# Gated delta-rule attention layer with convolution and a LoRA-expert feed-forward part

A Trainium2 kernel in raw Bass, and a series of changes to it. Each change is traced through the code, then its result is given.

The kernel runs in phases: layer norm and routing, a feed-forward loop of `NCH` = 4 trips, a projection and convolution loop of `NPC` = 8 trips, a recurrence of 32 supersteps in `NSUP // 2` = 16 trips of two, and a gated output projection. PE does the matmuls and transposes into eight PSUM banks, ACT and DVE evacuate and combine them, and SP moves staged tiles to DRAM and back. One SBUF tensor, `arena`, holds the tiles of all phases, so tiles of a later phase lie over words that an earlier phase used. Data hazards between instructions, those on one engine included, are ordered by explicit semaphores, whose awaited counts inside the loops are computed from the trip or superstep number.

## The inputs

The reference program's inputs, by name, type and shape:

~~~text
L0_attn_x: float32 [4, 512, 256]
L0_attn_Wq: float32 [2048, 256]
L0_attn_Wk: float32 [2048, 256]
L0_attn_Wv: float32 [2048, 256]
L0_attn_Wa: float32 [2048, 256]
L0_attn_ba: float32 [2048]
L0_attn_Wb: float32 [16, 256]
L0_attn_bb: float32 [16]
L0_attn_conv_q_w: float32 [2048, 1, 4]
L0_attn_conv_q_b: float32 [2048]
L0_attn_conv_k_w: float32 [2048, 1, 4]
L0_attn_conv_k_b: float32 [2048]
L0_attn_conv_v_w: float32 [2048, 1, 4]
L0_attn_conv_v_b: float32 [2048]
L0_attn_Wg: float32 [2048, 256]
L0_attn_ln_g: float32 [128]
L0_attn_ln_b: float32 [128]
L0_attn_Wo: float32 [256, 2048]
L0_ffn_W_router: float32 [256, 8]
L0_ffn_W_gate: float32 [256, 688]
L0_ffn_W_up: float32 [256, 688]
L0_ffn_W_down: float32 [688, 256]
L0_ffn_sA_gate: float32 [256, 8]
L0_ffn_sB_gate: float32 [8, 688]
L0_ffn_sA_up: float32 [256, 8]
L0_ffn_sB_up: float32 [8, 688]
L0_ffn_sA_down: float32 [688, 8]
L0_ffn_sB_down: float32 [8, 256]
L0_ffn_A_gate: float32 [8, 256, 8]
L0_ffn_B_gate: float32 [8, 8, 688]
L0_ffn_A_up: float32 [8, 256, 8]
L0_ffn_B_up: float32 [8, 8, 688]
L0_ffn_A_down: float32 [8, 688, 8]
L0_ffn_B_down: float32 [8, 8, 256]
L0_ffn_expert_bias: float32 [8]
~~~

## The kernel

This version passes the check below. Parts that the changes do not touch are left out, as marked.

~~~python
from contextlib import ExitStack
import concourse.bass as bass
from concourse import mybir
F32 = mybir.dt.float32
ALU = mybir.AluOpType
ACT = mybir.ActivationFunctionType
AX = mybir.AxisListType
B, T, D, H, DH = 4, 512, 256, 16, 128
NP = B * H
NT = B * T
KC = 4
E, R, DFF = 8, 8, 688
C = 16
BL = 4
NB = C // BL
NSUP = T // C
HALO = (KC - 1) * B
NI = 2 * C
LR = E * R + R
NF = (DFF + 127) // 128
FW = (DFF + NF - 1) // NF
FT = [min(FW, DFF - FW * f) for f in range(NF)]
NX = NT // 128
CH = 512
NCH = NT // CH
OFF = [0, 7, 12, 15]
K_SCALE = float(DH) ** -0.5
HALF = NP // 2
PC = 256
NPC = NT // PC
PT_ = PC // B
PSC = PT_ // C
OSC = CH // B // C
# ... lines 34 to 40 left out
NSMALL = WR0 + 2 * E
PIECES = []
# ... lines 43 to 46 left out
NPIECE = [len(x) for x in PIECES]
NXP = 4
NWK = 2 * sum(NPIECE) + 2 * NXP
WK0 = [2 * sum(NPIECE[:m]) for m in range(NB)]
NR = 16
SLOTS = [list(range(0, 5)), list(range(5, 10)), list(range(10, 14)), list(range(14, 18))]
ADD_AT = [[(0, 0), (1, 0), (1, 1), (2, 1), (3, 2)], [(0, 1), (1, 1), (2, 0), (2, 1), (3, 2)],
          [(0, 1), (1, 1), (2, 1), (3, 2)], [(0, 1), (1, 1), (2, 1), (3, 2)]]
NQ = 3 * H // 4
JOBS, FIRST, EXTRA = [], [], []
# ... lines 57 to 62 left out
NJ = len(JOBS)
WSLOT = {"q": 0, "k": 1, "v": 2, "a": 3}
TAPS = KC - 1
def build(nc, x_tm, wqT, wkT, wvT, waT, wgT, woT, small, w_gate, w_up, w_down, a_gate, b_gate,
          a_up, b_up, a_down, b_down, out):
    def dram(name, shape):
        return nc.dram_tensor(name, shape, F32, kind="Internal").ap()
# ... lines 70 to 75 left out
    with ExitStack() as ctx:
        def sb(name, shape):
            return ctx.enter_context(nc.sbuf_tensor(name, shape, F32))
        def sem(name):
            return ctx.enter_context(nc.semaphore(name))
        XNT = sb("XNT", [128, 2, HALO + NT])
        SM = sb("SM", [128, NSMALL])
        ident = sb("ident", [128, 128])
        ones = sb("ones", [128, 128])
        maskG = sb("maskG", [128, HALF])
        maskKT = sb("maskKT", [128, 2])
        mask8 = sb("mask8", [128, 8])
        eps = sb("eps", [128, 1])
        NARENA = 48256
        arena = sb("arena", [128, NARENA])
        CW = SM[:, CW0:CW0 + 3 * KC * H].rearrange("p (x i h) -> p x i h", x=3, i=KC)
        CB = SM[:, CB0:CB0 + 3 * H].rearrange("p (x h) -> p x h", x=3)
        BA = SM[:, BA0:BA0 + H]
        BB = SM[:, BB0:BB0 + H]
        LNG, LNB = SM[:, LN0:LN0 + 1], SM[:, LN0 + 1:LN0 + 2]
        WB = SM[:, WB0:WB0 + 2 * H].rearrange("p (c h) -> p c h", c=2)
        EB = SM[:, EB0:EB0 + E]
        WR = SM[:, WR0:WR0 + 2 * E].rearrange("p (c e) -> p c e", c=2)
        pos = [0]
        def take(n):
            pos[0] += n
            assert pos[0] <= NARENA
            return arena[:, pos[0] - n:pos[0]]
        W4 = take(4 * 2 * H * DH).rearrange("p (x c n) -> p x c n", x=4, c=2)
        after_w4 = pos[0]
        KQST = take(PSC * NI * NP)
        KRST = take(PSC * C * NP)
        BVST = take(PSC * C * NP)
        AST = take(PSC * C * NP)
        BETA = take(PSC * C * NP)
        PRE = take(2 * 4 * (HALO + PC)).rearrange("p (s h n) -> p s h n", s=2, h=4)
        ACC = take(3 * 4 * PC).rearrange("p (s h n) -> p s h n", s=3, h=4)
        SIG = take(2 * 4 * PC).rearrange("p (s h n) -> p s h n", s=2, h=4)
        def by_head(tile, h, nh=1, te=1, e=0):
            v = tile.rearrange("p (t e g b h) -> p e g h t b", e=te, g=2, b=B, h=8)[:, e, h // 8]
            return v[:, h % 8:h % 8 + nh]
        pos[0] = 0
        S = take(NP * DH).rearrange("v (p k) -> v p k", p=NP)
        Sr = S.rearrange("v (u a r e) k -> v u r a e k", u=4, a=2, r=4)
        Xf = [take(NI * NP)]
        take(4 * 8 * DH)
        KTBf = [take(2048)]
        assert pos[0] <= after_w4
        KQf = [take(NI * NP) for _ in range(2)]
        KRf = [take(C * NP) for _ in range(2)]
        BVf = [take(C * NP)]
        Af = [take(C * NP)]
        assert pos[0] <= after_w4 + PSC * NI * NP
        BVf.append(take(C * NP))
        Af.append(take(C * NP))
        assert pos[0] <= after_w4 + PSC * (NI + C) * NP
        STR = take(2 * 4 * DH).rearrange("k (s a e v) -> k s a e v", s=2, a=2, e=2)
        Xf.append(take(NI * NP))
        KTBf.insert(0, take(2048))
        X = [x.rearrange("v (i p) -> v i p", p=NP) for x in Xf]
        KTB = [x.rearrange("r (s e k) -> r s e k", s=8, e=2) for x in KTBf]
        KQ = [x.rearrange("k (i p) -> k i p", p=NP) for x in KQf]
        KR = [x.rearrange("k (a t p) -> k a t p", a=2, p=HALF) for x in KRf]
        BV = [x.rearrange("v (t p) -> v t p", p=NP) for x in BVf]
        A = [x.rearrange("v (t p) -> v t p", p=NP) for x in Af]
        W = take(C * NP).rearrange("v (a t p) -> v a t p", a=2, p=HALF)
        PR = take(16 * NP).rearrange("k (i p) -> k i p", p=NP)
        GBD = take(2 * 24 * HALF).rearrange("r (a i p) -> r a i p", a=2, i=24)
        G2 = take(8 * NI * 8).rearrange("r (s i p) -> r s i p", s=8, p=8)
        PPf = take(C * NP)
        PP = PPf.rearrange("v (p t) -> v p t", t=C)
        WHT = PPf[:, 0:256]
        TT = PPf[:, 256:256 + 7 * NP].rearrange("v (a i p) -> v a i p", a=2, i=7)
        KP = take(C * NP).rearrange("k (p t) -> k p t", t=C)
        PTf = take(8 * DH)
        PT = PTf.rearrange("r (s v) -> r s v", s=8)
        OT = take(C * NP)
        SFX = [take(NB * 3 * NP).rearrange("v (m j p) -> v m j p", m=NB, j=3) for _ in range(2)]
        ABL = [take(NB * NP).rearrange("v (m p) -> v m p", m=NB) for _ in range(2)]
        ASF = [take(NB * NP).rearrange("v (m p) -> v m p", m=NB) for _ in range(2)]
        ACH = [take(NP) for _ in range(2)]
        WGT = take(2 * H * DH).rearrange("p (c n) -> p c n", c=2)
        wgt_at = pos[0] - 2 * H * DH
        pos[0] = 0
        WO = take(H * D).rearrange("p (h d) -> p h d", h=H)
        OC = take(OSC * C * NP)
        GATE = take(H * CH).rearrange("p (h n) -> p h n", h=H)
        BASEC = take(4 * D).rearrange("p (q d) -> p q d", q=4)
        SQO = take(2 * CH).rearrange("p (s n) -> p s n", s=2)
        STD = take(2 * CH).rearrange("p (s n) -> p s n", s=2)
        RSTD = take(2 * CH).rearrange("p (s n) -> p s n", s=2)
        NRM = take(2 * CH).rearrange("p (s n) -> p s n", s=2)
        AFF = take(2 * CH).rearrange("p (s n) -> p s n", s=2)
        Z = take(2 * CH).rearrange("p (s n) -> p s n", s=2)
        YT = take(2 * CH).rearrange("p (c n) -> p c n", c=2)
# ... lines 171 to 173 left out
        XIN = take(NX * D).rearrange("p (n d) -> p n d", n=NX)
        XNf = take(NX * D)
        XN = XNf.rearrange("p (n d) -> p n d", n=NX)
        GT = XNf[:, 0:NX * 64].rearrange("p (n a b) -> p n a b", n=NX, a=E)
        EQ = XNf[:, 1024:1024 + NX * 64].rearrange("p (n a b) -> p n a b", n=NX, a=E)
        WEXP = XNf[:, 2048:2048 + NX * LR].rearrange("p (n l) -> p n l", n=NX)
        HID = XNf[:, 0:NF * CH].rearrange("p (f t) -> p f t", f=NF)
        WG = take(2 * DFF).rearrange("p (c f) -> p c f", c=2)
        WU = take(2 * DFF).rearrange("p (c f) -> p c f", c=2)
        WD = take(NF * D).rearrange("p (f d) -> p f d", f=NF)
        BG = take(DFF)
        BU = take(DFF)
        AD = take(NF * LR).rearrange("p (f l) -> p f l", f=NF)
        AG = take(2 * LR).rearrange("p (c l) -> p c l", c=2)
        AU = take(2 * LR).rearrange("p (c l) -> p c l", c=2)
        BD = take(D)
        WT = take(NT)
        XAG = take(CH)
        XAU = take(CH)
        SG = take(2 * CH).rearrange("p (s t) -> p s t", s=2)
        SQ = SG.rearrange("p s t -> p (s t)")
        HAD = take(CH)
        BASE = take(2 * D).rearrange("p (s d) -> p s d", s=2)
        ST8 = take(8 * NX).rearrange("p (k n) -> p k n", k=8)
        SC = take(NX * E).rearrange("p (n e) -> p n e", n=NX)
        BI = take(NX * E).rearrange("p (n e) -> p n e", n=NX)
        RK = take(NX * E).rearrange("p (n e) -> p n e", n=NX)
        tri = take(E * E).rearrange("p (e f) -> p e f", e=E)
        PS = ctx.enter_context(nc.psum_tensor("PS", [128, 8 * 512], F32))
        def bank(i, n=512, k=1):
            return PS[:, 512 * i:512 * i + n * k]
# ... lines 205 to 221 left out
        zeros, sfx = sem("zeros"), sem("suffix_products")
        up_psum, s_updated, s_scaled = sem("up_psum"), sem("s_updated"), sem("s_scaled")
        st_psum, st_ready, ro_psum, x_ready = sem("st_psum"), sem("st_ready"), sem("ro_psum"), sem("x_ready")
        prod_ready, bcast_psum = sem("prod_ready"), sem("bcast_psum")
        wk_full, wk_free = sem("work_full"), sem("work_free")
        w_ready, x_decayed, wg_ready, x_step = sem("w_ready"), sem("x_decayed"), sem("wg_ready"), sem("x_step")
        what_ready, x_blk = sem("what_ready"), sem("x_block_decayed")
        wht_psum, wht_ready = sem("wht_psum"), sem("wht_ready")
        kp_ready, kt_psum, kt_ready = sem("kp_ready"), sem("kt_psum"), sem("kt_ready")
        p_ready, pt_psum, pt_ready = sem("p_ready"), sem("pt_psum"), sem("pt_ready")
        o_ready, o_stored = sem("o_ready"), sem("o_stored")
        ld_last, ld_wo, oc_in, centre_ready = sem("ld_last"), sem("ld_wo"), sem("oc_in"), sem("centre_ready")
        gate_psum, gate_raw, gate_ready, base_in = sem("gate_psum"), sem("gate_raw"), sem("gate_ready"), sem("base_in")
        cen_psum, squared, var_psum, std = sem("cen_psum"), sem("squared"), sem("var_psum"), sem("std")
        rstd, normed, affine, gated = sem("rstd"), sem("normed"), sem("affine"), sem("gated")
        y_step, y_ready, yt_psum, fin, out_stored = sem("y_step"), sem("y_ready"), sem("yt_psum"), sem("out_tile"), sem("out_stored")
        block = ctx.enter_context(nc.Block())
        x_v = x_tm.rearrange("(n p) d -> p n d", p=128)
        @block.sync
        def _(sp):
# ... lines 242 to 264 left out
            def store_chunk(c, which):
                for dst, tile, staged, count, stored in (
                        (kq_d, KQST, silu_done, c * NQ + 2 * NQ // 3 + 3, kq_stored),
                        (kr_d, KRST, kr_staged, c * (NQ // 3) + NQ // 3, kr_stored),
                        (bv_d, BVST, silu_done, c * NQ + NQ + 3, bv_stored),
                        (a_d, AST, job_free, c * NJ + NJ + 8, a_stored))[which]:
                    sp.wait_ge(staged, count)
                    sp.dma_start(dst[bass.ds(c * PSC, PSC)].rearrange("s k x -> k s x"),
                                 tile.rearrange("k (s x) -> k s x", s=PSC)).then_inc(stored, 16)
            with sp.Fori(0, NPC - 1) as c:
                store_chunk(c, slice(0, 4))
            store_chunk(NPC - 1, slice(0, 2))
            def load(n, c):
                for dst, src in ((KQf, kq_d), (KRf, kr_d), (BVf, bv_d), (Af, a_d)):
                    s = src[n] if isinstance(n, int) else src[bass.ds(n, 1)].rearrange("s k x -> k (s x)")
                    sp.dma_start(dst[c], s).then_inc(in_ready[c], 16)
            def store_outputs(n):
                sp.wait_ge(o_ready, n + 2)
                sp.dma_start(o_d[bass.ds(n, 1)].rearrange("s v x -> v (s x)"), OT).then_inc(o_stored, 16)
# ... lines 284 to 339 left out
        def _(act):
# ... lines 341 to 365 left out
            for _ in range(8):
                nc.scalar.nop().then_inc(job_free, 1)
            with act.Fori(0, NPC) as c:
                def job(g):
# ... lines 370 to 384 left out
                def sigmoid(x):
                    act.wait_ge(tap_add, (c * NQ + x + 1) * (4 * TAPS))
                    nc.scalar.activation(SIG[:, x % 2], ACC[:, x % 3], ACT.Sigmoid).then_inc(sig_ready, 1)
                def stage_keys(x):
                    act.wait_ge(k_scaled, c * (NQ // 3) + x - NQ // 3 + 1)
                    if x == NQ // 3:
                        act.wait_ge(kr_stored, c * 16 + 16)
                    for h in range(4):
                        hh = 4 * (x - NQ // 3) + h
                        ins = nc.scalar.copy(KRST.rearrange("k (s g t b h) -> k g h s t b", s=PSC, g=2, b=B, h=8)[:, hh // 8, hh % 8],
                                             ACC[:, x % 3, h, :].rearrange("k (s t b) -> k s t b", s=PSC, b=B))
                    ins.then_inc(kr_staged, 1)
                for x in range(NQ):
                    act.wait_ge(silu_done, c * NQ + x + 1)
                    if NQ // 3 <= x - 3 < 2 * NQ // 3:
                        act.wait_ge(kr_staged, c * (NQ // 3) + x - 3 - NQ // 3 + 1)
                    for h in range(4):
                        job(FIRST[x] + h)
                    if x == 0:
                        act.wait_ge(silu_done, c * NQ + 3)
                    if x == NQ // 3:
                        act.wait_ge(a_stored, c * 16 + 16)
                    for g in EXTRA[x]:
                        job(g)
                    if x > 0:
                        sigmoid(x - 1)
                    if NQ // 3 <= x - 2 < 2 * NQ // 3:
                        stage_keys(x - 2)
                sigmoid(NQ - 1)
            act.wait_ge(zeros, 6)
            nc.scalar.nop().then_inc(o_ready, 1)
            with act.Fori(0, NSUP // 2) as i:
                for c in range(2):
                    n = i * 2 + c
                    d = 1 - c
                    def copies(k):
                        j = k - 2
                        if 0 <= j < NR:
                            u, r = divmod(j, 4)
                            act.wait_ge(ro_psum, n * NR + j + 1)
                            for e in range(2):
# ... lines 426 to 434 left out
                    def decay(k):
                        if k < NR:
                            u, r = divmod(k, 4)
                            act.wait_ge(s_updated, n * NR + k + 1)
                            for a in range(2):
                                for e in range(2):
                                    p = 16 * u + 8 * a + 2 * r + e
                                    ins = nc.scalar.mul(S[:, p, :], S[:, p, :], ACH[c][:, p:p + 1])
                            ins.then_inc(s_scaled, 1)
# ... lines 444 to 453 left out
                        if m < 2:
                            act.wait_ge(kt_psum, n * 2 + m + 1)
                            for s in range(4):
                                for e in range(2):
                                    ins = nc.scalar.mul(KTB[c][:, 4 * m + s, e, :], bank(0)[:, DH * s:DH * (s + 1)], maskKT[:, e:e + 1])
                            ins.then_inc(kt_ready, 1)
                    for k in range(2):
                        act.wait_ge(pt_psum, n * 2 + k + 1)
                        nc.scalar.copy(PT[:, 4 * k:4 * k + 4, :], bank(7 * k).rearrange("r (s v) -> r s v", s=4)).then_inc(pt_ready, 1)
                    act.wait_ge(x_step, n * C + C)
                    act.wait_ge(o_stored, n * 16 + 16)
                    nc.scalar.copy(OT.rearrange("v (t p) -> v t p", p=NP), X[c].rearrange("v (t e) p -> v e t p", e=2)[:, 1]).then_inc(o_ready, 1)
            act.wait_ge(o_stored, 16 * NSUP + 16)
            for h in range(H):
                act.wait_ge(gate_psum, h + 1)
                nc.scalar.copy(GATE[:, h, :], bank(h % 4)).then_inc(gate_raw, 1)
            def gate_sigmoid(q, count):
                act.wait_ge(gate_raw, count)
                g = GATE[:, 4 * q:4 * q + 4, :]
                nc.scalar.activation(g, g, ACT.Sigmoid).then_inc(gate_ready, 1)
            def project_out(c, more):
                for h in range(H + 4 if more else H + 2):
# ... lines 476 to 478 left out
                    if 0 <= h - 1 < H:
                        act.wait_ge(var_psum, c * H + h)
                        nc.scalar.activation(STD[:, (h - 1) % 2, :], bank(4 + (h - 1) % 2), ACT.Sqrt, bias=eps[:, 0:1], scale=1.0 / DH).then_inc(std, 1)
                    if 0 <= h - 2 < H:
                        act.wait_ge(normed, c * H + h - 1)
# ... lines 484 to 504 left out
        def _(dve):
            tt = nc.vector.tensor_tensor
            for c in range(4):
                cs = slice(4 * c, 4 * c + 4)
                dve.wait_ge(ld_x[c], 16)
                nc.vector.tensor_reduce(ST8[:, 0, cs], XIN[:, cs, :], AX.X, ALU.add).then_inc(ln_step, 1)
                dve.wait_ge(ln_step, 5 * c + 1)
                nc.vector.tensor_scalar(ST8[:, 3, cs], ST8[:, 0, cs], -1.0 / D, None, ALU.mult).then_inc(ln_step, 1)
                dve.wait_ge(ln_step, 5 * c + 2)
                tt(XN[:, cs, :], XIN[:, cs, :], ST8[:, 3, cs].unsqueeze(2).to_broadcast([128, 4, D]), ALU.add).then_inc(ln_step, 1)
                dve.wait_ge(ln_step, 5 * c + 3)
                tt(SQ.rearrange("p (n d) -> p n d", n=4), XN[:, cs, :], XN[:, cs, :], ALU.mult).then_inc(ln_step, 1)
                dve.wait_ge(ln_step, 5 * c + 4)
                nc.vector.tensor_reduce(ST8[:, 1, cs], SQ.rearrange("p (n d) -> p n d", n=4), AX.X, ALU.add).then_inc(ln_var, 1)
                dve.wait_ge(ln_std, c + 1)
                nc.vector.reciprocal(ST8[:, 4, cs], ST8[:, 2, cs]).then_inc(ln_step, 1)
                dve.wait_ge(ln_step, 5 * c + 5)
                tt(XN[:, cs, :], XN[:, cs, :], ST8[:, 4, cs].unsqueeze(2).to_broadcast([128, 4, D]), ALU.mult).then_inc(xn_ready, 1)
            dve.wait_ge(consts, 7)
            nc.vector.tensor_reduce(maskG[:, :], ident[:, :].rearrange("r (j p) -> r p j", p=HALF), AX.X, ALU.add).then_inc(masks, 1)
            nc.vector.tensor_reduce(mask8[:, :], ident[:, :].rearrange("r (p t) -> r p t", p=8), AX.X, ALU.add).then_inc(masks, 1)
            nc.vector.tensor_reduce(maskKT[:, :], ident[:, :].rearrange("r (g e i) -> r e g i", g=4, e=2), AX.XY, ALU.add).then_inc(masks, 1)
            dve.wait_ge(ld_small, 16)
            dve.wait_ge(scores, 1)
            steps = [0]
            def link(ins):
                ins.then_inc(rt_step, 1)
                steps[0] += 1
                dve.wait_ge(rt_step, steps[0])
            link(tt(BI[:, :, :], SC[:, :, :], EB.unsqueeze(1).to_broadcast([128, NX, E]), ALU.add))
            other = BI.unsqueeze(2).to_broadcast([128, NX, E, E])
# ... lines 536 to 553 left out
            dve.wait_ge(wT_ready, 4)
            nc.vector.nop().then_inc(had_ready, 1)
            with dve.Fori(0, NCH) as c:
                wt = WT[0:LR, bass.ds(c * CH, CH)]
# ... lines 558 to 568 left out
                for q in range(4):
                    dve.wait_ge(ffn_psum, c * 4 + q + 1)
                    dve.wait_ge(base_stored[q % 2], c * 32 + 16 * (q // 2) + 16)
                    tt(BASE[:, q % 2, :], bank(6 + q % 2, D), XIN[:, bass.ds(c * 4 + q, 1), :].rearrange("p a d -> p (a d)"), ALU.add).then_inc(base_ready, 1)
            for _ in range(3):
                nc.vector.nop().then_inc(silu_done, 1)
            with dve.Fori(0, NPC) as c:
                def conv(x):
                    kind = JOBS[FIRST[x]][0]
                    w = "qkv".index(kind)
                    dve.wait_ge(job_free, c * NJ + 8 + FIRST[x] + 4)
                    for i in range(TAPS):
                        for h in range(4):
                            hh = 4 * (x % (NQ // 3)) + h
                            if i > 0:
                                dve.wait_ge(tap_add, (c * NQ + x) * (4 * TAPS) + 4 * (i - 1) + h + 1)
                            acc = ACC[:, x % 3, h, :]
                            nc.vector.scalar_tensor_tensor(acc, PRE[:, x % 2, h, B * i:B * i + PC], CW[:, w, i, hh:hh + 1], acc, ALU.mult, ALU.add).then_inc(tap_add, 1)
                def finish(x):
                    kind, h0, _ = JOBS[FIRST[x]]
                    acc, sig = ACC[:, x % 3], SIG[:, x % 2]
                    acc_t = acc.rearrange("p h (t b) -> p h t b", b=B)
                    dve.wait_ge(sig_ready, c * NQ + x + 1)
                    if kind == "q":
                        if x == 0:
                            dve.wait_ge(kq_stored, c * 16 + 16)
                        tt(by_head(KQST, h0, 4, 2, 1), acc_t, sig.rearrange("p h (t b) -> p h t b", b=B), ALU.mult).then_inc(silu_done, 1)
                    elif kind == "k":
                        nc.vector.scalar_tensor_tensor(acc, sig, K_SCALE, acc, ALU.mult, ALU.mult).then_inc(k_scaled, 1)
                        dve.wait_ge(k_scaled, c * (NQ // 3) + x - NQ // 3 + 1)
                        tt(by_head(KQST, h0, 4, 2, 0), acc_t, by_head(BETA, h0, 4), ALU.mult).then_inc(silu_done, 1)
                    else:
                        tt(acc, acc, sig, ALU.mult).then_inc(v_silu, 1)
                        dve.wait_ge(v_silu, c * (NQ // 3) + x - 2 * NQ // 3 + 1)
                        if x == 2 * NQ // 3:
                            dve.wait_ge(bv_stored, c * 16 + 16)
                        tt(by_head(BVST, h0, 4), acc_t, by_head(BETA, h0, 4), ALU.mult).then_inc(silu_done, 1)
                for x in range(NQ):
                    conv(x)
# ... lines 608 to 610 left out
            def decays(base, c):
                A4 = Af[c].rearrange("v (m j p) -> v m j p", m=NB, j=BL)
                nc.vector.tensor_copy(SFX[c][:, :, 2, :], A4[:, :, 3, :]).then_inc(sfx, 1)
                tt(SFX[c][:, :, 1, :], A4[:, :, 2, :], A4[:, :, 3, :], ALU.mult).then_inc(sfx, 1)
                dve.wait_ge(sfx, base + 2)
                tt(SFX[c][:, :, 0, :], A4[:, :, 1, :], SFX[c][:, :, 1, :], ALU.mult).then_inc(sfx, 1)
                dve.wait_ge(sfx, base + 3)
                tt(ABL[c], A4[:, :, 0, :], SFX[c][:, :, 0, :], ALU.mult).then_inc(sfx, 1)
                dve.wait_ge(sfx, base + 4)
                nc.vector.tensor_copy(ASF[c][:, 2, :], ABL[c][:, 3, :]).then_inc(sfx, 1)
                tt(ASF[c][:, 1, :], ABL[c][:, 2, :], ABL[c][:, 3, :], ALU.mult).then_inc(sfx, 1)
                dve.wait_ge(sfx, base + 6)
                tt(ASF[c][:, 0, :], ABL[c][:, 1, :], ASF[c][:, 1, :], ALU.mult).then_inc(sfx, 1)
                dve.wait_ge(sfx, base + 7)
                tt(ACH[c], ABL[c][:, 0, :], ASF[c][:, 0, :], ALU.mult).then_inc(sfx, 1)
            def prods(m, j, c):
                t = BL * m + j
                e, hi = 2 * t + 1, 2 * BL * (m + 1)
                tt(PR[:, OFF[j]:OFF[j] + hi - e, :].rearrange("k i (a p) -> k a i p", a=2), KQ[c][:, e:hi, :].rearrange("k i (a p) -> k a i p", a=2),
                   KR[c][:, :, t, :].unsqueeze(2).to_broadcast([128, 2, hi - e, HALF]), ALU.mult).then_inc(prod_ready, 1)
            dve.wait_ge(job_full, NPC * NJ)
            dve.wait_ge(silu_done, NPC * NQ + 3)
            for tile in (PTf, KTBf[1], Xf[0]):
                nc.vector.memset(tile, 0.0).then_inc(zeros, 1)
            dve.wait_ge(bv_stored, 16 * NPC + 16)
            dve.wait_ge(a_stored, 16 * NPC + 16)
            dve.wait_ge(in_ready[0], 64)
            for c in range(2):
                nc.vector.memset(ASF[c][:, NB - 1, :], 1.0).then_inc(zeros, 1)
            dve.wait_ge(zeros, 6)
            decays(0, 0)
            for j in range(BL):
                prods(0, j, 0)
            with dve.Fori(0, NSUP // 2) as i:
                for c in range(2):
# ... lines 646 to 649 left out
                    def mask_piece(m, u):
                        if m < NB - 1:
                            half, a, b = PIECES[m][u]
                            k = WK0[m] + u
                            dve.wait_ge(wk_full, wk + k + 1)
                            tt(GBD[:, half, a - 8:b - 8, :], bank(3 + k % 2)[:, 0:HALF * (b - a)].rearrange("r (i p) -> r i p", p=HALF),
                               maskG[:, :].unsqueeze(1).to_broadcast([128, b - a, HALF]), ALU.mult).then_inc(wk_free, 1)
                        else:
                            k = WK0[m] + u
                            dve.wait_ge(wk_full, wk + k + 1)
                            tt(G2[:, 2 * u:2 * u + 2].rearrange("r s i p -> r (s i) p"), bank(3 + k % 2).rearrange("r (x p) -> r x p", p=8),
                               mask8[:, :].unsqueeze(1).to_broadcast([128, 2 * NI, 8]), ALU.mult).then_inc(wk_free, 1)
                    def add_updates(m, at):
                        for k, x in zip(SLOTS[m], ADD_AT[m]):
                            if x == at and k < NR:
                                u, r = divmod(k, 4)
                                dve.wait_ge(up_psum, n * NR + k + 1)
                                sv = Sr[:, u, r].rearrange("v a e k -> v a (e k)")
                                tt(sv, sv, bank(7).rearrange("v (a x) -> v a x", a=2), ALU.add).then_inc(s_updated, 1)
                    for m in range(NB):
                        hi = 2 * BL * (m + 1)
                        for j in range(BL):
# ... lines 672 to 695 left out
                            xs = Xc[:, e:hi, :].rearrange("v i (a p) -> v a i p", a=2)
                            tt(xs, xs, TT[:, :, 0:hi - e, :], ALU.add).then_inc(x_step, 1)
                            add_updates(m, (j, 1))
                        wl = W[:, :, BL * m:BL * m + 3, :]
                        tt(wl, wl, SFX[c][:, m, :, :].rearrange("v j (a p) -> v a j p", a=2), ALU.mult).then_inc(what_ready, 1)
                        if m < NB - 1:
# ... lines 702 to 704 left out
                            for u, (half, a, b) in enumerate(PIECES[m]):
                                k = WK0[m] + NPIECE[m] + u
                                dve.wait_ge(wk_full, wk + k + 1)
                                xs = Xc[:, a:b, HALF * half:HALF * (half + 1)]
                                tt(xs, xs, bank(3 + k % 2)[:, 0:HALF * (b - a)].rearrange("v (i p) -> v i p", p=HALF), ALU.add).then_inc(wk_free, 1)
                            dve.wait_ge(wk_free, wk + WK0[m + 1])
                    dve.wait_ge(what_ready, n * NB + NB)
                    for a in range(2):
                        ps = slice(HALF * a, HALF * (a + 1))
                        tt(PP[:, ps, :].rearrange("v p (m j) -> v m j p", j=BL), W[:, a, :, :].rearrange("v (m j) p -> v m j p", j=BL),
                           ASF[c][:, :, ps].unsqueeze(2).to_broadcast([128, NB, BL, HALF]), ALU.mult).then_inc(p_ready, 1)
                    decays(n * 8 + 8, d)
                    dve.wait_ge(x_ready, n * NR + NR)
                    for u in range(NXP):
                        k = WK0[NB - 1] + NXP + u
                        dve.wait_ge(wk_full, wk + k + 1)
                        xs = X[d][:, :, 16 * u:16 * u + 16].rearrange("v i (a p) -> v a i p", a=2)
                        tt(xs, xs, bank(3 + u).rearrange("v (a i p) -> v a i p", a=2, p=8), ALU.add).then_inc(wk_free, 1)
                    dve.wait_ge(wk_free, wk + NWK)
            nc.vector.nop().then_inc(fin, 1)
            dve.wait_ge(oc_in, 16)
            nc.vector.tensor_scalar(centre, ident[:, :], -1.0 / DH, None, ALU.add).then_inc(centre_ready, 1)
            with dve.Fori(0, NCH) as c:
                for h in range(H + 1):
                    if h < H:
                        dve.wait_ge(std, c * H + h + 1)
                        nc.vector.reciprocal(RSTD[:, h % 2, :], STD[:, h % 2, :]).then_inc(rstd, 1)
                        dve.wait_ge(rstd, c * H + h + 1)
                        tt(NRM[:, h % 2, :], bank(h % 3), RSTD[:, h % 2, :], ALU.mult).then_inc(normed, 1)
# ... lines 734 to 742 left out
                for q in range(4):
                    dve.wait_ge(yt_psum, c * 4 + 2 * (q // 2) + 2)
                    tt(BASEC[:, q, :], bank(4 + q // 2)[:, D * (q % 2):D * (q % 2 + 1)], BASEC[:, q, :], ALU.add).then_inc(fin, 1)
        @block.tensor
        def _(pe):
# ... lines 748 to 768 left out
            with pe.Fori(0, NCH) as c:
# ... lines 770 to 791 left out
                for q in range(4):
# ... lines 793 to 796 left out
                    if q == 0:
                        pe.wait_ge(had_ready, c + 2)
                    mm(bank(6 + q % 2, D), HAD[0:LR, 128 * q:128 * (q + 1)], BD[0:LR, :], start=False, stop=True).then_inc(ffn_psum, 1)
            pe.wait_ge(base_ready, NX)
            pe.wait_ge(ld_attn, 16 * 4)
# ... lines 802 to 814 left out
            def broadcast_products(prod_count):
                pe.wait_ge(prod_ready, prod_count)
                for a in range(2):
                    mm(bank(1 + a).rearrange("v (i p) -> v i p", p=HALF), ones[:, :], PR[:, :, HALF * a:HALF * (a + 1)], start=True, stop=True).then_inc(bcast_psum, 1)
            def key_products(m, u, c):
                half, a, b = PIECES[m][u]
                k = WK0[m] + u
                mm(bank(3 + k % 2)[:, 0:HALF * (b - a)].rearrange("r (i p) -> r i p", p=HALF), KR[c][:, half, BL * m:BL * (m + 1), :].rearrange("k t p -> k (t p)"),
                   KQ[c][:, a:b, HALF * half:HALF * (half + 1)], start=True, stop=True).then_inc(wk_full, 1)
            pe.wait_ge(in_ready[0], 64)
            pe.wait_ge(zeros, 6)
# ... lines 826 to 828 left out
            with pe.Fori(0, NSUP // 2) as i:
                for c in range(2):
                    n = i * 2 + c
                    d = 1 - c
                    wk = n * NWK
                    def update(k):
                        if k < NR:
                            u, r = divmod(k, 4)
                            if k > 0:
                                pe.wait_ge(s_updated, n * NR + k)
                            rows = slice(32 * r, 32 * r + 32)
                            for a in range(2):
                                s = 2 * u + a
                                ins = mm(bank(7)[:, 256 * a:256 * (a + 1)], PT[rows, s, :], KTB[d][rows, s].rearrange("r e k -> r (e k)"), start=True, stop=True)
                            ins.then_inc(up_psum, 1)
                    def read(k):
                        j = k - 2
                        if 0 <= j < NR:
                            u, r = divmod(j, 4)
                            if j == 0:
                                pe.wait_ge(in_ready[d], (i + 1 + c) * 64)
                            else:
                                pe.wait_ge(x_ready, n * NR + j)
                            pe.wait_ge(st_ready, n * NR + j + 1)
                            for a in range(2):
                                for e in range(2):
                                    q = 2 * a + e
                                    p0 = 16 * u + 8 * a + 4 * (r // 2)
                                    ins = mm(bank(5)[:, 4 * NI * q:4 * NI * (q + 1)].rearrange("v (i p) -> v i p", p=4), STR[:, j % 2, a, e, :],
                                             KQ[d][:, :, p0:p0 + 4], start=True, stop=True)
                            ins.then_inc(ro_psum, 1)
                        j = k - 1
                        if 0 <= j < NR:
                            u, r = divmod(j, 4)
                            pe.wait_ge(s_scaled, n * NR + j + 1)
                            if j > 0:
                                pe.wait_ge(st_ready, n * NR + j)
                            for a in range(2):
                                for e in range(2):
                                    q = 2 * a + e
                                    ins = nc.tensor.transpose(bank(6)[:, DH * q:DH * (q + 1)], Sr[:, u, r, a, e, :], ident[:, :])
                            ins.then_inc(st_psum, 1)
                    def products(m, u):
                        k = WK0[m] + u
                        pe.wait_ge(wk_free, wk + k - 1)
                        if m < NB - 1:
                            key_products(m, u, c)
                        else:
                            for a in range(2):
                                s = 2 * u + a
                                ins = mm(bank(3 + k % 2)[:, 256 * a:256 * (a + 1)].rearrange("r (i p) -> r i p", p=8), KP[:, 8 * s:8 * s + 8, :].rearrange("k p t -> k (p t)"),
                                         KQ[d][:, :, 8 * s:8 * s + 8], start=True, stop=True)
                            ins.then_inc(wk_full, 1)
                    for m in range(NB):
                        np_ = NPIECE[m] if m < NB - 1 else NXP
                        for x, k in enumerate(SLOTS[m]):
                            update(k)
                            if m < NB - 1 and k == SLOTS[m][-1]:
                                if m > 0:
                                    pe.wait_ge(kt_ready, n * 2 + m)
                                pe.wait_ge(what_ready, n * NB + m + 1)
                                for a in range(2):
                                    ins = nc.tensor.transpose(bank(0)[:, 128 * a:128 * (a + 1)], W[:, a, BL * m:BL * (m + 1), :].rearrange("v t p -> v (t p)"), ident[:, :])
# ... lines 892 to 896 left out
                        if m < NB - 1:
                            pe.wait_ge(wht_ready, n * 3 + m + 1)
                            for u, (half, a, b) in enumerate(PIECES[m]):
                                k = WK0[m] + NPIECE[m] + u
                                pe.wait_ge(wk_free, wk + k - 1)
                                mm(bank(3 + k % 2)[:, 0:HALF * (b - a)].rearrange("r (i p) -> r i p", p=HALF), WHT[:, 128 * half:128 * (half + 1)], GBD[:, half, a - 8:b - 8, :],
                                   start=True, stop=True).then_inc(wk_full, 1)
# ... lines 904 to 938 left out
            def gate(h, xs, b):
                for kt in range(2):
                    ins = mm(bank(b), WGT[:, kt, DH * h:DH * (h + 1)], xs[kt], start=(kt == 0), stop=(kt == 1))
                ins.then_inc(gate_psum, 1)
# ... lines 943 to 984 left out
def kernel(**inputs):
# ... lines 986 to 989 left out
    def attn(k):
        return a["L0_attn_" + k]
    def ffn(k):
        return a["L0_ffn_" + k]
    def per_head(v):
        return np.moveaxis(v.reshape(H, DH, -1), 0, -1).reshape(DH, -1)
    def two_tiles(v):
        return v.reshape(2, 128, -1).transpose(1, 0, 2).reshape(128, -1)
    def rows(v):
        return np.broadcast_to(v[None, :], (128, v.shape[0]))
    def lora_a(experts, shared):
        return np.concatenate([experts.transpose(1, 0, 2).reshape(shared.shape[0], -1), shared], axis=1)
    def lora_b(experts, shared):
        return np.concatenate([experts.reshape(-1, shared.shape[1]), shared], axis=0)
# ... lines 1004 to 1019 left out
    args = [nc.dram_tensor(k, v.shape, mybir.dt.from_np(v.dtype), kind="ExternalInput").ap() for k, v in arrays.items()]
    args.append(nc.dram_tensor("out", (NT, D), F32, kind="ExternalOutput").ap())
# ... lines 1022 to 1026 left out
~~~

## The check

Each version is built for the chip and then run in the instruction-level simulator with its race detector on. The run must end, and the outputs must be finite and agree with the reference within bounds. A version can fail by a data race (a PSUM bank conflict among them), a semaphore race, a deadlock, NaN or inf, wrong values, a read of memory that it has not written, or a refusal by the build. The simulator fills memory that was never written with NaN and refuses most reads of bytes that still belong to an earlier tile.

## Change 1, to the kernel above

~~~diff
--- before.py
+++ after.py
@@ -629,7 +629,6 @@
                 tt(PR[:, OFF[j]:OFF[j] + hi - e, :].rearrange("k i (a p) -> k a i p", a=2), KQ[c][:, e:hi, :].rearrange("k i (a p) -> k a i p", a=2),
                    KR[c][:, :, t, :].unsqueeze(2).to_broadcast([128, 2, hi - e, HALF]), ALU.mult).then_inc(prod_ready, 1)
             dve.wait_ge(job_full, NPC * NJ)
-            dve.wait_ge(silu_done, NPC * NQ + 3)
             for tile in (PTf, KTBf[1], Xf[0]):
                 nc.vector.memset(tile, 0.0).then_inc(zeros, 1)
             dve.wait_ge(bv_stored, 16 * NPC + 16)
~~~

The change removes DVE's wait on `silu_done` that stood before the memsets of `PTf`, `KTBf[1]` and `Xf[0]`. Two things are to be checked: whether all accesses to the `BETA` words under `PTf`, including those of the last `finish`, are ordered before its memset, and whether `job_full` at `NPC * NJ` orders PE's last `W4` reads before the memsets of `KTBf[1]` and `Xf[0]`.

`BETA` occupies `arena` words 36864–40960, and `PTf`, in the next layout, 39424–40448, wholly inside it. In the value branch of `finish`, DVE reads `BETA` at all 64 time positions with `tt(by_head(BVST, h0, 4), acc_t, by_head(BETA, h0, 4), ALU.mult).then_inc(silu_done, 1)`. The last such call, x = 11 of trip 7, raises `silu_done` to 3 + 8 · 12 = 99, exactly the count the removed line awaited.

Its completion raises nothing else. SP's `bv_d` store waits for that 99, but `dve.wait_ge(bv_stored, 16 * NPC + 16)` stands after the memsets. Issue order alone does not help: the Trainium skill's VectorE page says the gap between two instructions is no data-visibility fence. The memset of `PTf` is therefore unordered against that read of `BETA`.

`Xf[0]` at 8192–10240 and `KTBf[1]` at 14336–16384 lie in `W4`, words 0–16384. Their guard, `dve.wait_ge(job_full, NPC * NJ)`, stays, and the wait on `silu_done`, which DVE itself raises, gave DVE no further order with PE. The race is on `BETA` alone.

Verdict: it fails with a data race.

Result: the version failed with a data race.

~~~text
RaceCondition: Single-core race (core 0)
WRITE(arena) without proper synchronization with prior op READ(arena) which is DVE instruction #1434, but this WRITE is only synchronized with DVE instructions through #1433.
Prior Instruction I-2614 : DVE TensorTensor wait:S[v_silu]>=R[DVE_tmp_2463] out=[dt.float32@arena_set+28708:[[48256, 128], [1, 4], [64, 64], [8, 4]]] in=[dt.float32@arena_set+45152:[[48256, 128], [1, 1024]], dt.float32@arena_set+36900:[[48256, 128], [1, 4], [64, 64], [8, 4]]] op=AluOpType.mult  update:S[silu_done]++1
Current Instruction I-2618 : DVE Memset wait:S[job_full]>=512 out=[dt.float32@arena_set+39424:[[48256, 128], [1, 1024]]] mode=Const constant=0  update:S[zeros]++1
~~~

## Change 2, to the kernel above

~~~diff
--- before.py
+++ after.py
@@ -85,6 +85,7 @@
         maskG = sb("maskG", [128, HALF])
         maskKT = sb("maskKT", [128, 2])
         mask8 = sb("mask8", [128, 8])
+        mask4 = sb("mask4", [128, 4])
         eps = sb("eps", [128, 1])
         NARENA = 48256
         arena = sb("arena", [128, NARENA])
@@ -118,7 +119,7 @@
         S = take(NP * DH).rearrange("v (p k) -> v p k", p=NP)
         Sr = S.rearrange("v (u a r e) k -> v u r a e k", u=4, a=2, r=4)
         Xf = [take(NI * NP)]
-        take(4 * 8 * DH)
+        PTZ = take(4 * 8 * DH).rearrange("r (g s v) -> r g s v", g=4, s=8)
         KTBf = [take(2048)]
         assert pos[0] <= after_w4
         KQf = [take(NI * NP) for _ in range(2)]
@@ -228,7 +229,7 @@
         what_ready, x_blk = sem("what_ready"), sem("x_block_decayed")
         wht_psum, wht_ready = sem("wht_psum"), sem("wht_ready")
         kp_ready, kt_psum, kt_ready = sem("kp_ready"), sem("kt_psum"), sem("kt_ready")
-        p_ready, pt_psum, pt_ready = sem("p_ready"), sem("pt_psum"), sem("pt_ready")
+        p_ready, pt_psum, pt_ready, ptz_ready = sem("p_ready"), sem("pt_psum"), sem("pt_ready"), sem("ptz_ready")
         o_ready, o_stored = sem("o_ready"), sem("o_stored")
         ld_last, ld_wo, oc_in, centre_ready = sem("ld_last"), sem("ld_wo"), sem("oc_in"), sem("centre_ready")
         gate_psum, gate_raw, gate_ready, base_in = sem("gate_psum"), sem("gate_raw"), sem("gate_ready"), sem("base_in")
@@ -413,6 +414,8 @@
                 sigmoid(NQ - 1)
             act.wait_ge(zeros, 6)
             nc.scalar.nop().then_inc(o_ready, 1)
+            for _ in range(8):
+                nc.scalar.nop().then_inc(ptz_ready, 1)
             with act.Fori(0, NSUP // 2) as i:
                 for c in range(2):
                     n = i * 2 + c
@@ -460,6 +463,10 @@
                     for k in range(2):
                         act.wait_ge(pt_psum, n * 2 + k + 1)
                         nc.scalar.copy(PT[:, 4 * k:4 * k + 4, :], bank(7 * k).rearrange("r (s v) -> r s v", s=4)).then_inc(pt_ready, 1)
+                    act.wait_ge(pt_ready, n * 2 + 2)
+                    for k in range(2):
+                        for g in range(4):
+                            nc.scalar.mul(PTZ[:, g, 4 * k:4 * k + 4, :], PT[:, 4 * k:4 * k + 4, :], mask4[:, g:g + 1]).then_inc(ptz_ready, 1)
                     act.wait_ge(x_step, n * C + C)
                     act.wait_ge(o_stored, n * 16 + 16)
                     nc.scalar.copy(OT.rearrange("v (t p) -> v t p", p=NP), X[c].rearrange("v (t e) p -> v e t p", e=2)[:, 1]).then_inc(o_ready, 1)
@@ -523,6 +530,7 @@
             dve.wait_ge(consts, 7)
             nc.vector.tensor_reduce(maskG[:, :], ident[:, :].rearrange("r (j p) -> r p j", p=HALF), AX.X, ALU.add).then_inc(masks, 1)
             nc.vector.tensor_reduce(mask8[:, :], ident[:, :].rearrange("r (p t) -> r p t", p=8), AX.X, ALU.add).then_inc(masks, 1)
+            nc.vector.tensor_reduce(mask4[:, :], ident[:, :].rearrange("r (g x) -> r g x", g=4), AX.X, ALU.add).then_inc(masks, 1)
             nc.vector.tensor_reduce(maskKT[:, :], ident[:, :].rearrange("r (g e i) -> r e g i", g=4, e=2), AX.XY, ALU.add).then_inc(masks, 1)
             dve.wait_ge(ld_small, 16)
             dve.wait_ge(scores, 1)
@@ -629,8 +637,7 @@
                 tt(PR[:, OFF[j]:OFF[j] + hi - e, :].rearrange("k i (a p) -> k a i p", a=2), KQ[c][:, e:hi, :].rearrange("k i (a p) -> k a i p", a=2),
                    KR[c][:, :, t, :].unsqueeze(2).to_broadcast([128, 2, hi - e, HALF]), ALU.mult).then_inc(prod_ready, 1)
             dve.wait_ge(job_full, NPC * NJ)
-            dve.wait_ge(silu_done, NPC * NQ + 3)
-            for tile in (PTf, KTBf[1], Xf[0]):
+            for tile in (PTZ[:, :, :, :], KTBf[1], Xf[0]):
                 nc.vector.memset(tile, 0.0).then_inc(zeros, 1)
             dve.wait_ge(bv_stored, 16 * NPC + 16)
             dve.wait_ge(a_stored, 16 * NPC + 16)
@@ -715,11 +722,10 @@
                            ASF[c][:, :, ps].unsqueeze(2).to_broadcast([128, NB, BL, HALF]), ALU.mult).then_inc(p_ready, 1)
                     decays(n * 8 + 8, d)
                     dve.wait_ge(x_ready, n * NR + NR)
-                    for u in range(NXP):
-                        k = WK0[NB - 1] + NXP + u
-                        dve.wait_ge(wk_full, wk + k + 1)
-                        xs = X[d][:, :, 16 * u:16 * u + 16].rearrange("v i (a p) -> v a i p", a=2)
-                        tt(xs, xs, bank(3 + u).rearrange("v (a i p) -> v a i p", a=2, p=8), ALU.add).then_inc(wk_free, 1)
+                    for g in range(4):
+                        dve.wait_ge(wk_full, wk + WK0[NB - 1] + 1 + g + 1)
+                        xs = X[d].rearrange("v i (s g e) -> v g s i e", s=8, g=4)[:, g]
+                        tt(xs, xs, bank(3 + g).rearrange("v (s i e) -> v s i e", s=8, e=2), ALU.add).then_inc(wk_free, 1)
                     dve.wait_ge(wk_free, wk + NWK)
             nc.vector.nop().then_inc(fin, 1)
             dve.wait_ge(oc_in, 16)
@@ -836,10 +842,11 @@
                             u, r = divmod(k, 4)
                             if k > 0:
                                 pe.wait_ge(s_updated, n * NR + k)
-                            rows = slice(32 * r, 32 * r + 32)
+                            if u % 2 == 0:
+                                pe.wait_ge(ptz_ready, n * 8 + 4 * (u // 2) + r + 1)
                             for a in range(2):
                                 s = 2 * u + a
-                                ins = mm(bank(7)[:, 256 * a:256 * (a + 1)], PT[rows, s, :], KTB[d][rows, s].rearrange("r e k -> r (e k)"), start=True, stop=True)
+                                ins = mm(bank(7)[:, 256 * a:256 * (a + 1)], PTZ[:, r, s, :], KTB[d][:, s].rearrange("r e k -> r (e k)"), start=True, stop=True)
                             ins.then_inc(up_psum, 1)
                     def read(k):
                         j = k - 2
~~~

The change feeds `update` from masked copies in `PTZ`, zeroes `PTZ` instead of `PTf` without the `silu_done` wait, and regroups DVE's final additions to `X[d]`. Two things are to be checked: whether each new `wk_full` count guarantees that `bank(3 + g)` holds products in the order `(s i e)`, and whether `ptz_ready` orders each `PTZ` write before the `update` reading it.

For `m = NB - 1`, `products` puts four key products in `bank(3 + k % 2)` and raises `wk_full` to `wk + WK0[NB - 1]` plus 1 to 4; `mask_piece` turns them into `G2`. The removed lines show the counts of the additions: `bank(3 + u)` is ready at `WK0[NB - 1] + NXP + u + 1`, plus 5 to 8. The diff leaves PE's side of these products and `NWK` unchanged.

The new waits ask for plus 2 to 5. At `g = 0`, plus 2 comes from the second key product, three increments before the bank 3 product of the addition is complete. The `x_ready` wait above counts `read` steps, not these products. DVE thus reads bank 3 unordered against PE's write, a collision by the skill's PSUM page. A second fault, reading `(a i p)` data as `(s i e)`, would show only when outputs are compared, after the run.

`ptz_ready` gets 8 from nops behind `zeros`, then mul (k, g) gives 8n + 8 + 4k + g + 1. `update` waits for 8n + 4(u//2) + r + 1, so that place holds.

Verdict: it fails with a data race.

Result: the version failed with a data race.

~~~text
PsumBankConflict: PSUM bank conflict (core 0): DVE READ(PS) and the earlier PE WRITE(PS) both use PSUM bank 3, partitions 0-31, and nothing orders them: the earlier instruction is PE instruction #1874 and engine DVE is only synchronized with PE instructions through #1862. Two engines may not access one 2048-byte PSUM bank within the same 32-partition quadrant at the same time, reads included and whether or not their bytes overlap (here partitions 0-127 on PE and 0-127 on DVE): the bank is one single-ported RAM per partition and the hardware does not arbitrate. On trn2 the NEFF runs to completion and NRT reports TRAINIUM_NC_ERROR_TYPE_PSUM_COLLISION (NRT_EXEC_COMPLETED_WITH_ERR, code 1004), a colliding read can return corrupted data and a colliding Activation or DVE write is mostly dropped; measured for every pairing of a PE write, an Activation read or write and a DVE read or write in one block, clean across quadrants and across banks. Order the two with a semaphore wait, or put them on different banks. (neuron-cc's scheduler fences such pairs, in a pass concourse does not run; Tile serializes the accesses to each PSUM bank.)
[cut]
~~~

## Change 3, to the kernel above

~~~diff
--- before.py
+++ after.py
@@ -118,7 +118,6 @@
         S = take(NP * DH).rearrange("v (p k) -> v p k", p=NP)
         Sr = S.rearrange("v (u a r e) k -> v u r a e k", u=4, a=2, r=4)
         Xf = [take(NI * NP)]
-        take(4 * 8 * DH)
         KTBf = [take(2048)]
         assert pos[0] <= after_w4
         KQf = [take(NI * NP) for _ in range(2)]
@@ -629,7 +628,6 @@
                 tt(PR[:, OFF[j]:OFF[j] + hi - e, :].rearrange("k i (a p) -> k a i p", a=2), KQ[c][:, e:hi, :].rearrange("k i (a p) -> k a i p", a=2),
                    KR[c][:, :, t, :].unsqueeze(2).to_broadcast([128, 2, hi - e, HALF]), ALU.mult).then_inc(prod_ready, 1)
             dve.wait_ge(job_full, NPC * NJ)
-            dve.wait_ge(silu_done, NPC * NQ + 3)
             for tile in (PTf, KTBf[1], Xf[0]):
                 nc.vector.memset(tile, 0.0).then_inc(zeros, 1)
             dve.wait_ge(bv_stored, 16 * NPC + 16)
~~~

The change deletes the unnamed `take(4 * 8 * DH)`, which moves every later tile of that layout down the arena, and removes DVE's `silu_done` wait before the memsets. Two things are to be checked: whether all accesses to the staging words now under `PTf` are ordered before its memset, and whether PE's last reads of the `W4` words now under `KQf` are ordered before `load` writes them.

Without the 4096 words, `PTf` moves to 35328–36352, inside `AST` at 32768–36864. SP reads `AST` in the `a_d` entry of `store_chunk`, which raises `a_stored`. DVE's `dve.wait_ge(a_stored, 16 * NPC + 16)` stands after the memsets, so the last `AST` store and the memset of `PTf` are unordered: one fault.

`KQf[0]` moves from 16384 to 12288–14336. `W4` gives each of its four slots 4096 words, and `WSLOT` puts `"a"` in slot 3, 12288–16384. Before, the tiles loaded for superstep 0 lay within `KQST`, so the `KQST` store freed them. For the last trip SP issues `store_chunk(NPC - 1, slice(0, 2))`, waiting for `silu_done` at 95 and `kr_staged` at 32: groups 0 to 7 of 12. The `AST` entry, which waits for every job of the trip, is outside that slice, and `load` itself waits for nothing.

Those counts free `KQST`, not PE's `a` weights, so the load overwrites `W4` words PE still reads. This is met first, because the memsets follow `finish` of group 11.

Verdict: it fails with a data race.

Result: the version failed with a data race.

~~~text
RaceCondition: Single-core race (core 0)
WRITE(arena) without proper synchronization with prior op READ(arena) which is PE instruction #1641, but this WRITE is only synchronized with PE instructions through #1632. The current op is SDMA packets on HWDGE queue of SP (qSPDynamicHW) engines 0,1,2,3,4,5,6,7,8,9,10,11,12,13,14,15 (#65 on engine 0).
Prior Instruction I-4172 :  PE Matmult wait:S[job_free]>=R[PE_tmp_4169] out=[dt.float32@PS_set+1024:[[4096, 128], [1, 256]]] in=[dt.float32@XNT_set:R[PE_tmp_3866][[4120, 128], [1, 256]], dt.float32@arena_set+13824:[[48256, 128], [1, 128]]] start_tensor_calc=True stop_tensor_calc=False tile_size=(128, 128) tile_position=(0, 0) 
[cut]
~~~
